# Two layers of group norm and four-direction recurrent convolution scans, residually added

A Trainium2 kernel in Tile, and a series of changes to it. Each change is traced through the code, then its result is given.

The input holds 32 images of 48 channels, 64 rows and 128 columns, so `HP` is 32, `WP` is 64, and the images form 8 chains of `G = 4`, dealt to two lanes written as Python generators that take turns at each `yield`. A lane loads image tiles through `load_x`, gets group statistics with `bn_stats` and two mask matmuls, and writes the normalized chain into its own tile of `maps`. `scan` then runs down, up, right and left; each `step` issues three matmuls into a PSUM tile and one VectorE instruction that adds bias and input, and the upward pass keeps its rows in `carry` tiles that `place` copies into the map. At `v == 24` of the left pass `early` starts reloading x tiles, and the tail adds the scan result to each and stores it to `mid` or `out`. The x tiles are fixed buffers reused in code order, so tracked dependences order every reuse, provided that the last reader of a buffer stands in the code before the load that overwrites it.

## The inputs

The reference program's inputs, by name, type and shape:

~~~text
x: float32 [32, 48, 64, 128]
L0_conv_down_w: float32 [48, 48, 5]
L0_conv_down_b: float32 [48]
L0_conv_right_w: float32 [48, 48, 5]
L0_conv_right_b: float32 [48]
L0_conv_left_w: float32 [48, 48, 5]
L0_conv_left_b: float32 [48]
L1_conv_down_w: float32 [48, 48, 5]
L1_conv_down_b: float32 [48]
L1_conv_right_w: float32 [48, 48, 5]
L1_conv_right_b: float32 [48]
L1_conv_left_w: float32 [48, 48, 5]
L1_conv_left_b: float32 [48]
~~~

## The kernel

This version passes the check below.

~~~python
from contextlib import ExitStack
import concourse.bass as bass
import concourse.tile as tile
from concourse import mybir
from concourse._compat import with_exitstack
F32 = mybir.dt.float32
AF = mybir.ActivationFunctionType
ALU = mybir.AluOpType
C = 48
ODD = 64
P = ODD + C
TAPS = 5
GROUPS = 16
GN_EPS = 1e-5
G = 4
LANES = 2
NX = 2
DOWN, RIGHT, LEFT = range(3)
SIDES = (slice(0, C), slice(ODD, ODD + C))
@with_exitstack
def kernel_body(
    ctx: ExitStack,
    tc: tile.TileContext,
    x: bass.AP,
    w: bass.AP,
    bias: bass.AP,
    mask: bass.AP,
    out: bass.AP,
):
    nc = tc.nc
    B, _, H, W = x.shape
    HP, WP = H // 2, W // 2
    NCHAINS = B // G
    SEG = 512
    NSEG = HP * W // SEG
    cpool = ctx.enter_context(tc.tile_pool(name="cpool", bufs=1))
    carry_pool = ctx.enter_context(tc.tile_pool(name="carry", bufs=2))
    stat_pool = ctx.enter_context(tc.tile_pool(name="stat", bufs=2))
    dram = ctx.enter_context(tc.tile_pool(name="dram", bufs=1, space=bass.MemoryType.DRAM))
    ps_scan = ctx.enter_context(
        tc.tile_pool(name="ps_scan", bufs=3, space=bass.MemoryType.PSUM)
    )
    ps_stat = ctx.enter_context(
        tc.tile_pool(name="ps_stat", bufs=1, space=bass.MemoryType.PSUM)
    )
    w_sb = cpool.tile([P, 2, 3, 3, P], F32, tag="w_sb", name="w_sb")
    b_sb = cpool.tile([P, 2, 3], F32, tag="b_sb", name="b_sb")
    mask_sb = cpool.tile([P, P], F32, tag="mask_sb", name="mask_sb")
    xts = [
        [cpool.tile([P, HP, W], F32, tag=f"x{i}_{k}", name=f"x{i}_{k}") for k in range(NX)]
        for i in range(LANES)
    ]
    maps = [
        cpool.tile([P, G, WP, 2, HP], F32, tag=f"map{i}", name=f"map{i}")
        for i in range(LANES)
    ]
    lasts = [
        cpool.tile([P, G, WP], F32, tag=f"last{i}", name=f"last{i}") for i in range(LANES)
    ]
    mid = dram.tile([B, C, H, W], F32, tag="mid", name="mid")
    for i, t in enumerate(maps + [xt for lane in xts for xt in lane]):
        eng = nc.vector if i % 2 else nc.gpsimd
        eng.memset(t[32:64], 0.0)
    nc.scalar.dma_start(mask_sb, mask)
    nc.scalar.dma_start(b_sb, bias)
    nc.scalar.dma_start(w_sb, w)
    def rows(ap: bass.AP, b: int, side: int) -> bass.AP:
        return ap[b].rearrange("c (q r) w -> r c q w", r=2)[side]
    def load_x(lane: int, src: bass.AP, b: int) -> bass.AP:
        xt = xts[lane][b % G % NX]
        for side in range(2):
            nc.sync.dma_start(xt[SIDES[side]], rows(src, b, side))
        return xt
    def store_x(dst: bass.AP, b: int, xt: bass.AP):
        for side in range(2):
            nc.sync.dma_start(rows(dst, b, side), xt[SIDES[side]])
    def add_scan(lane: int, j: int, xt: bass.AP):
        nc.gpsimd.tensor_tensor(
            xt, xt, maps[lane][:, j].rearrange("c p r q -> c q (p r)"), ALU.add
        )
    def stats(xt: bass.AP, key: str):
        def small(n, name):
            return stat_pool.tile([P, n], F32, tag=name, name=f"{name}_{key}")
        st = stat_pool.tile([P, NSEG, 6], F32, tag="st", name=f"st_{key}")
        flat = xt.rearrange("c q w -> c (q w)")
        for s in range(NSEG):
            nc.vector.bn_stats(st[:, s, :], flat[:, bass.ts(s, SEG)])
        mv = small(2, "mv")
        nc.vector.bn_aggr(mv, st.rearrange("c s k -> c (s k)"))
        ps = ps_stat.tile([P, 2], F32, tag="ps_stat", name=f"ps_stat_{key}")
        nc.tensor.matmul(ps[:, 0:1], mask_sb, mv[:, 0:1], start=True, stop=True)
        mean = small(1, "mean")
        nc.vector.tensor_copy(mean, ps[:, 0:1])
        dev = small(1, "dev")
        nc.vector.tensor_sub(dev, mv[:, 0:1], mean)
        sq = small(1, "sq")
        nc.vector.scalar_tensor_tensor(sq, dev, dev, mv[:, 1:2], ALU.mult, ALU.add)
        nc.tensor.matmul(ps[:, 1:2], mask_sb, sq, start=True, stop=True)
        var = small(1, "var")
        nc.vector.tensor_scalar(var, ps[:, 1:2], GN_EPS, None, ALU.add)
        std = small(1, "std")
        nc.scalar.activation(std, var, AF.Sqrt)
        r0 = small(1, "r0")
        nc.vector.reciprocal(r0, std)
        t0 = small(1, "t0")
        nc.vector.scalar_tensor_tensor(t0, var, r0, r0, ALU.mult, ALU.mult)
        t1 = small(1, "t1")
        nc.vector.tensor_scalar(t1, t0, -0.5, 1.5, ALU.mult, ALU.add)
        scale = small(1, "scale")
        nc.vector.tensor_mul(scale, r0, t1)
        offset = small(1, "offset")
        nc.vector.scalar_tensor_tensor(offset, mean, -1.0, scale, ALU.mult, ALU.mult)
        return scale, offset
    def normalize(lane: int, j: int, xt: bass.AP, scale: bass.AP, offset: bass.AP):
        view = xt.rearrange("c q (p r) -> c p r q", r=2)
        for hs in range(2):
            hsl = SIDES[hs]
            nc.scalar.activation(
                maps[lane][SIDES[0], j, :, hs, :],
                view[hsl, :, 0, :],
                AF.Identity,
                bias=offset[hsl],
                scale=scale[hsl],
            )
            nc.gpsimd.tensor_scalar(
                maps[lane][SIDES[1], j, :, hs, :],
                view[hsl, :, 1, :],
                scale[hsl],
                offset[hsl],
                ALU.mult,
                ALU.add,
            )
    def step(lane: int, layer: int, way: int, key: str, prev, inp, dst):
        n = prev.shape[2]
        ps = ps_scan.tile([P, G, n], F32, tag=f"ps{lane}", name=f"ps_{key}")
        wt = w_sb[:, layer, way]
        nc.tensor.matmul(ps, wt[:, 1], prev, start=True, stop=False)
        nc.tensor.matmul(
            ps[:, :, 1:n], wt[:, 0], prev[:, :, 0 : n - 1], start=False, stop=False
        )
        nc.tensor.matmul(
            ps[:, :, 0 : n - 1], wt[:, 2], prev[:, :, 1:n], start=False, stop=True
        )
        nc.vector.scalar_tensor_tensor(
            dst, ps, b_sb[:, layer, way : way + 1], inp, ALU.add, ALU.add
        )
    def place(lane: int, h: int, carry: bass.AP):
        q, hs = divmod(h, 2)
        for ws in range(2):
            nc.scalar.copy(maps[lane][SIDES[hs], :, :, ws, q], carry[SIDES[ws]])
    def scan(lane: int, layer: int, key: str, early):
        m, last = maps[lane], lasts[lane]
        def row(h):
            return m[:, :, :, h % 2, h // 2]
        def col(v):
            return m[:, :, v // 2, v % 2, :]
        for h in range(1, H):
            dst = row(h) if h < H - 1 else last
            step(lane, layer, DOWN, f"{key}d{h}", row(h - 1), row(h), dst)
            yield
        place(lane, H - 1, last)
        prev = last
        for h in range(H - 2, -1, -1):
            carry = carry_pool.tile(
                [P, G, WP], F32, tag=f"carry{lane}", name=f"carry_{key}u{h}"
            )
            inp = row(h - 1) if h else last
            step(lane, layer, DOWN, f"{key}u{h}", prev, inp, carry)
            place(lane, h, carry)
            prev = carry
            yield
        for v in range(1, W):
            step(lane, layer, RIGHT, f"{key}r{v}", col(v - 1), col(v), col(v))
            yield
        for v in range(W - 2, -1, -1):
            if v == 24:
                early()
            step(lane, layer, LEFT, f"{key}l{v}", col(v + 1), col(v), col(v))
            yield
    def run_lane(lane: int):
        chains = list(range(lane, NCHAINS, LANES))
        for j in range(G):
            b = chains[0] * G + j
            xt = load_x(lane, x, b)
            normalize(lane, j, xt, *stats(xt, f"x{b}"))
            yield
        for ci, chain in enumerate(chains):
            b0 = chain * G
            for layer, (src, dst) in enumerate(((x, mid), (mid, out))):
                tiles = []
                def fetch():
                    tiles.append(load_x(lane, src, b0 + len(tiles)))
                def early():
                    for _ in range(NX):
                        fetch()
                yield from scan(lane, layer, f"{chain}L{layer}", early)
                for j in range(G):
                    xt, b = tiles[j], b0 + j
                    add_scan(lane, j, xt)
                    store_x(dst, b, xt)
                    yield
                    if layer == 0:
                        normalize(lane, j, xt, *stats(xt, f"m{b}"))
                    elif ci + 1 < len(chains):
                        nb = chains[ci + 1] * G + j
                        xt = load_x(lane, x, nb)
                        normalize(lane, j, xt, *stats(xt, f"x{nb}"))
                    if len(tiles) < G:
                        fetch()
                    yield
    lanes = [run_lane(i) for i in range(LANES)]
    while lanes:
        lanes = [lane for lane in lanes if next(lane, "end") != "end"]
_WAYS = ("down", "right", "left")
def _weights(np, inputs):
    w = np.zeros((P, 2, 3, 3, P), np.float32)
    b = np.zeros((P, 2, 3), np.float32)
    for layer in range(2):
        for way, name in enumerate(_WAYS):
            taps = np.asarray(inputs[f"L{layer}_conv_{name}_w"]).transpose(2, 1, 0)
            bias = np.asarray(inputs[f"L{layer}_conv_{name}_b"])
            for so in range(2):
                b[SIDES[so], layer, way] = bias
                for si in range(2):
                    for d in range(3):
                        k = 2 * (d - 1) + si - so + TAPS // 2
                        if 0 <= k < TAPS:
                            w[SIDES[si], layer, way, d, SIDES[so]] = taps[k]
    return w, b
def _group_mask(np):
    group = np.full(P, -1)
    for s in SIDES:
        group[s] = np.arange(C) // (C // GROUPS)
    same = (group[:, None] == group[None, :]) & (group[:, None] >= 0)
    return np.where(same, np.float32(GROUPS / (2 * C)), np.float32(0))
def kernel(**inputs):
    import numpy as np
    import concourse.bacc as bacc
    from concourse.bass_utils import run_bass_kernel_spmd
    x = np.ascontiguousarray(inputs["x"])
    w, b = _weights(np, inputs)
    arrays = {"in_x": x, "in_w": w, "in_b": b, "in_mask": _group_mask(np)}
    nc = bacc.Bacc("TRN2", target_bir_lowering=False, num_devices=1)
    args = [
        nc.dram_tensor(name, a.shape, mybir.dt.from_np(a.dtype), kind="ExternalInput").ap()
        for name, a in arrays.items()
    ]
    args.append(nc.dram_tensor("out_0", x.shape, F32, kind="ExternalOutput").ap())
    with tile.TileContext(nc) as tc:
        kernel_body(tc, *args)
    r = run_bass_kernel_spmd(nc, [arrays], core_ids=[0])
    return r.results[0]["out_0"]
~~~

## The check

Each version is built for the chip and then run in the instruction-level simulator with its race detector on. The run must end, and the outputs must be finite and agree with the reference within bounds. A version can fail by a data race (a PSUM bank conflict among them), a semaphore race, a deadlock, NaN or inf, wrong values, a read of memory that it has not written, or a refusal by the build. The simulator fills memory that was never written with NaN and refuses most reads of bytes that still belong to an earlier tile. Tile gives a tile its slot at its first write; tiles of one tag take their slots in the order in which the code first writes them, while other ready work may be reordered; a deadlock over slots is found when the kernel is built.

## Change 1, to the kernel above

~~~diff
--- before.py
+++ after.py
@@ -34,8 +34,8 @@
     SEG = 512
     NSEG = HP * W // SEG
     cpool = ctx.enter_context(tc.tile_pool(name="cpool", bufs=1))
-    carry_pool = ctx.enter_context(tc.tile_pool(name="carry", bufs=2))
-    stat_pool = ctx.enter_context(tc.tile_pool(name="stat", bufs=2))
+    carry_pool = ctx.enter_context(tc.tile_pool(name="carry", bufs=3))
+    stat_pool = ctx.enter_context(tc.tile_pool(name="stat", bufs=3))
     dram = ctx.enter_context(tc.tile_pool(name="dram", bufs=1, space=bass.MemoryType.DRAM))
     ps_scan = ctx.enter_context(
         tc.tile_pool(name="ps_scan", bufs=3, space=bass.MemoryType.PSUM)
@@ -46,10 +46,7 @@
     w_sb = cpool.tile([P, 2, 3, 3, P], F32, tag="w_sb", name="w_sb")
     b_sb = cpool.tile([P, 2, 3], F32, tag="b_sb", name="b_sb")
     mask_sb = cpool.tile([P, P], F32, tag="mask_sb", name="mask_sb")
-    xts = [
-        [cpool.tile([P, HP, W], F32, tag=f"x{i}_{k}", name=f"x{i}_{k}") for k in range(NX)]
-        for i in range(LANES)
-    ]
+    xts = [cpool.tile([P, HP, W], F32, tag=f"x{i}", name=f"x{i}") for i in range(NX)]
     maps = [
         cpool.tile([P, G, WP, 2, HP], F32, tag=f"map{i}", name=f"map{i}")
         for i in range(LANES)
@@ -58,16 +55,18 @@
         cpool.tile([P, G, WP], F32, tag=f"last{i}", name=f"last{i}") for i in range(LANES)
     ]
     mid = dram.tile([B, C, H, W], F32, tag="mid", name="mid")
-    for i, t in enumerate(maps + [xt for lane in xts for xt in lane]):
+    for i, t in enumerate(xts + maps):
         eng = nc.vector if i % 2 else nc.gpsimd
         eng.memset(t[32:64], 0.0)
     nc.scalar.dma_start(mask_sb, mask)
     nc.scalar.dma_start(b_sb, bias)
     nc.scalar.dma_start(w_sb, w)
+    free_x = {"next": 0}
     def rows(ap: bass.AP, b: int, side: int) -> bass.AP:
         return ap[b].rearrange("c (q r) w -> r c q w", r=2)[side]
-    def load_x(lane: int, src: bass.AP, b: int) -> bass.AP:
-        xt = xts[lane][b % G % NX]
+    def load_x(src: bass.AP, b: int) -> bass.AP:
+        xt = xts[free_x["next"]]
+        free_x["next"] = (free_x["next"] + 1) % NX
         for side in range(2):
             nc.sync.dma_start(xt[SIDES[side]], rows(src, b, side))
         return xt
@@ -178,39 +177,55 @@
             step(lane, layer, LEFT, f"{key}l{v}", col(v + 1), col(v), col(v))
             yield
     def run_lane(lane: int):
+        m = maps[lane]
         chains = list(range(lane, NCHAINS, LANES))
-        for j in range(G):
-            b = chains[0] * G + j
-            xt = load_x(lane, x, b)
-            normalize(lane, j, xt, *stats(xt, f"x{b}"))
-            yield
         for ci, chain in enumerate(chains):
             b0 = chain * G
-            for layer, (src, dst) in enumerate(((x, mid), (mid, out))):
-                tiles = []
-                def fetch():
-                    tiles.append(load_x(lane, src, b0 + len(tiles)))
+            if ci == 0:
+                for j in range(G):
+                    xt = load_x(x, b0 + j)
+                    normalize(lane, j, xt, *stats(xt, f"{chain}a{j}"))
+                    yield
+            for layer in range(2):
+                src = x if layer == 0 else mid
+                loaded = []
                 def early():
-                    for _ in range(NX):
-                        fetch()
+                    loaded.extend(load_x(src, b0 + j) for j in range(NX - 1))
                 yield from scan(lane, layer, f"{chain}L{layer}", early)
                 for j in range(G):
-                    xt, b = tiles[j], b0 + j
+                    xt = loaded[j]
                     add_scan(lane, j, xt)
-                    store_x(dst, b, xt)
-                    yield
                     if layer == 0:
-                        normalize(lane, j, xt, *stats(xt, f"m{b}"))
-                    elif ci + 1 < len(chains):
-                        nb = chains[ci + 1] * G + j
-                        xt = load_x(lane, x, nb)
-                        normalize(lane, j, xt, *stats(xt, f"x{nb}"))
-                    if len(tiles) < G:
-                        fetch()
-                    yield
+                        store_x(mid, b0 + j, xt)
+                        yield
+                        if len(loaded) < G:
+                            loaded.append(load_x(src, b0 + len(loaded)))
+                        yield
+                        normalize(lane, j, xt, *stats(xt, f"{chain}b{j}"))
+                        yield
+                    else:
+                        store_x(out, b0 + j, xt)
+                        yield
+                        if ci + 1 < len(chains):
+                            nxt = load_x(x, chains[ci + 1] * G + j)
+                            yield
+                        if len(loaded) < G:
+                            loaded.append(load_x(src, b0 + len(loaded)))
+                        yield
+                        if ci + 1 < len(chains):
+                            normalize(
+                                lane, j, nxt, *stats(nxt, f"{chains[ci + 1]}a{j}")
+                            )
+                            yield
     lanes = [run_lane(i) for i in range(LANES)]
-    while lanes:
-        lanes = [lane for lane in lanes if next(lane, "end") != "end"]
+    stagger = (2 * H + 2 * W) // LANES
+    live = [True] * LANES
+    tick = 0
+    while any(live):
+        for i in range(LANES):
+            if live[i] and tick >= i * stagger:
+                live[i] = next(lanes[i], "end") != "end"
+        tick += 1
 _WAYS = ("down", "right", "left")
 def _weights(np, inputs):
     w = np.zeros((P, 2, 3, 3, P), np.float32)
~~~

The two lanes now draw x tiles from one ring of `NX` buffers in `xts`, the second lane starts `stagger` ticks later, the tail loop is reordered, and `carry_pool` and `stat_pool` get three buffers. Two things are to be checked: whether each tile in `loaded` and `nxt` keeps its data until its last reader before `load_x` hands out its buffer again, and whether `stagger` keeps the lanes' holds on `xts` apart.

`free_x` hands out buffers in turn, so with `NX = 2` load n+2 overwrites load n. In a layer 0 tail `early` makes load 0; j = 0 adds and stores it, makes load 1, then runs `normalize` on load 0, and load 2 comes only in j = 1. In layer 1, load 0 is stored to `out`, `nxt` is load 1, load 2 takes load 0's buffer, `normalize` reads `nxt`, and j = 1 then puts load 3 into load 1's buffer. Both patterns repeat up to j = 3, and a lane's last chain, which has no `nxt`, loads in layer 1 as in layer 0, so within a lane each last reader precedes the overwriting load.

`scan` yields 63 + 63 + 127 + 127 = 380 times; the two tails yield 12 and 16 times, the second only 8 in a lane's last chain. Lane 0 holds tiles over ticks 359 to 395 and 751 to 791, repeating every 788. `stagger` is 384 // 2 = 192, so lane 1 holds them over 551 to 587 and 943 to 983, before lane 0's next hold at 1147. Lane 1's opening loads, at ticks 192 to 195, are each normalized within their tick. No two holds meet.

Verdict: it passes the check.

Result: the version passed the check.

## Change 2, on top of change 1

~~~diff
--- before.py
+++ after.py
@@ -14,7 +14,7 @@
 GN_EPS = 1e-5
 G = 4
 LANES = 2
-NX = 2
+NX = 3
 DOWN, RIGHT, LEFT = range(3)
 SIDES = (slice(0, C), slice(ODD, ODD + C))
 @with_exitstack
@@ -34,8 +34,8 @@
     SEG = 512
     NSEG = HP * W // SEG
     cpool = ctx.enter_context(tc.tile_pool(name="cpool", bufs=1))
-    carry_pool = ctx.enter_context(tc.tile_pool(name="carry", bufs=3))
-    stat_pool = ctx.enter_context(tc.tile_pool(name="stat", bufs=3))
+    carry_pool = ctx.enter_context(tc.tile_pool(name="carry", bufs=2))
+    stat_pool = ctx.enter_context(tc.tile_pool(name="stat", bufs=2))
     dram = ctx.enter_context(tc.tile_pool(name="dram", bufs=1, space=bass.MemoryType.DRAM))
     ps_scan = ctx.enter_context(
         tc.tile_pool(name="ps_scan", bufs=3, space=bass.MemoryType.PSUM)
~~~

The shared ring `xts` grows from two buffers to three, so `early` loads two tiles instead of one, and `carry_pool` and `stat_pool` go from three buffers to two. Two things are to be checked: whether `load_x` never hands out a buffer whose tile in `loaded` or `nxt` is still to be read, and whether two slots per tag suffice for the tiles of `carry_pool` and `stat_pool` that are live together.

With `NX = 3`, load n+3 overwrites load n, and `early` makes loads 0 and 1. In layer 0, j = 0 makes load 2 and normalizes load 0; j = 1 then makes load 3 in load 0's buffer. In layer 1, loads 2, 4, 6 and 7 are `nxt`, and 3 and 5 join `loaded`; a lane's last chain has no `nxt` and loads there as in layer 0. Loads 3, 4 and 6 overwrite 0, 1 and 3 after their `store_x`; loads 5 and 7 overwrite 2 and 4 after their `normalize`.

Between lanes, `scan` yields 380 times and the tails 12 and 16, so lane 0 holds tiles in ticks 359 to 395 and 751 to 791 of each 788. Lane 1 runs 192 ticks later, in 551 to 587 and 943 to 983, which falls between those holds.

An upward step has at most two live tiles of its lane's `carry` tag: `prev` and the new `carry`. The slot it takes belonged to the tile before `prev`, whose matmuls and `place` stand earlier in the code. `stats` creates each tag once, and `normalize` consumes `scale` and `offset` before any yield, so two slots suffice. Three x tiles beside pools of the first kernel's sizes take less space than its four.

Verdict: it passes the check.

Result: the version passed the check.

## Change 3, to the kernel above

~~~diff
--- before.py
+++ after.py
@@ -14,7 +14,7 @@
 GN_EPS = 1e-5
 G = 4
 LANES = 2
-NX = 2
+NX = 3
 DOWN, RIGHT, LEFT = range(3)
 SIDES = (slice(0, C), slice(ODD, ODD + C))
 @with_exitstack
~~~

Each lane gets three x buffers instead of two, so `load_x` picks by `b % G % 3` and `early` loads three tiles of the chain ahead. Two things are to be checked: whether the six tiles of `xts` fit in SBUF beside `maps`, `w_sb` and the other pools, and whether every tile in `tiles` is last read before `load_x` reuses its buffer.

One x tile `[P, HP, W]` takes 32 × 128 × 4 bytes, 16 KiB per partition, and each has its own tag in `cpool`. Two lanes of three make 96 KiB. Each of the two `maps` takes 4 × 64 × 2 × 32 × 4 bytes, 64 KiB, so 128 KiB more. The Trainium skill's page "SBUF — State Buffer" gives a partition 224 KiB active, of which 16 KiB goes to DMA-descriptor scratch, leaving 208. `xts` and `maps` alone come to 224 KiB; `lasts` adds 2 KiB, and `w_sb`, `mask_sb` and `b_sb` add 8,536 bytes. `cpool` therefore cannot be placed, before `carry_pool` or `stat_pool` asks for a byte.

The index `b % G % NX` gives buffers 0, 1, 2, 0. `early` fills all three, and `fetch` brings tile 3 into buffer 0 only after tile 0 was added, stored and, in layer 0, normalized. In layer 1 each next-chain tile goes into the buffer just stored and is normalized before `fetch`. That place holds; the build stops on space.

Verdict: the build refuses it.

Result: the version was refused by the build.

~~~text
ValueError: Not enough space for pool "cpool" with 234.34375 kb per partition, max_allocated=0 in MemoryType.SB. There was 207.8740234375 kb per partition left
  Pool allocated at kernel.py:36
  line 250, in kernel: kernel_body(tc, *args)
~~~

## Change 4, to the kernel above

~~~diff
--- before.py
+++ after.py
@@ -34,8 +34,8 @@
     SEG = 512
     NSEG = HP * W // SEG
     cpool = ctx.enter_context(tc.tile_pool(name="cpool", bufs=1))
-    carry_pool = ctx.enter_context(tc.tile_pool(name="carry", bufs=2))
-    stat_pool = ctx.enter_context(tc.tile_pool(name="stat", bufs=2))
+    carry_pool = ctx.enter_context(tc.tile_pool(name="carry", bufs=3))
+    stat_pool = ctx.enter_context(tc.tile_pool(name="stat", bufs=3))
     dram = ctx.enter_context(tc.tile_pool(name="dram", bufs=1, space=bass.MemoryType.DRAM))
     ps_scan = ctx.enter_context(
         tc.tile_pool(name="ps_scan", bufs=3, space=bass.MemoryType.PSUM)
~~~

The pools `carry_pool` and `stat_pool` go from two buffers per tag to three, and nothing else is altered. Two things are to be checked: whether `prev` in the upward pass of `scan` still names a tile whose slot is held until `step` and `place` have read it, and whether the added slots fit in SBUF beside `xts`, `maps` and `w_sb`.

In the upward pass `step` reads `prev` with three matmuls and its `scalar_tensor_tensor` writes the new `carry`; `place` reads that tile, and `prev = carry` passes it to the next step. At most two tiles of a lane's tag are needed at once. With three slots a new `carry` takes the slot of the tile three rows earlier, whose matmuls and `place` stand earlier in the code. This place holds.

For space, `cpool` holds four x tiles of 16 KiB, two `maps` of 64 KiB and two `lasts` of 1 KiB, which is 198,656 bytes, plus 8,536 for `w_sb`, `mask_sb` and `b_sb`: 207,192 bytes per partition. The Trainium skill's page "SBUF — State Buffer" leaves 224 − 16 = 208 KiB, or 212,992 bytes, so at most 5,800 remain.

A `carry` tile `[P, G, WP]` takes 4 × 64 × 4 = 1,024 bytes. Two tags with three slots need 6,144, which is at least 344 too many. `stat_pool` is opened on the next line, so `carry_pool` is met first.

Verdict: the build refuses it.

Result: the version was refused by the build.

~~~text
ValueError: Not enough space for pool "carry" with 6 kb per partition, max_allocated=0 in MemoryType.SB. There was 5.5 kb per partition left
  Pool allocated at kernel.py:37
  line 250, in kernel: kernel_body(tc, *args)
~~~
